# Eleven one-hot gathered columns in the two Chebyshev passes, and destination-row loading and filling split into two halves

A Trainium2 kernel in raw Bass, reviewed for correctness before it was run.

## The reference

~~~python
import numpy as np
import jax
import jax.numpy as jnp
def _softmax(x, axis=-1):
    return jax.nn.softmax(x, axis=axis)
def _gelu(x):
    return jax.nn.gelu(x, approximate=True)
def _silu(x):
    return jax.nn.silu(x)
def _sigmoid(x):
    return jax.nn.sigmoid(x)
def _layernorm(x, axis=-1, eps=1e-05):
    m = jnp.mean(x, axis=axis, keepdims=True)
    v = jnp.var(x, axis=axis, keepdims=True)
    return (x - m) / jnp.sqrt(v + eps)
def _scatter_add(tgt, idx, src, axis=0):
    return tgt.at[idx].add(src)
def _segment_sum(src, seg, n):
    return jax.ops.segment_sum(src, seg, n)
kernel_name = 'mk_gnn_resnorm_d4_gnn_r32_dc1c43'
def setup_inputs(seed: int=0):
    np.random.seed(seed)
    _w = jnp.asarray
    def _rec_inputs():
        import jax
        import jax.numpy as jnp
        _gk = jax.random.key(seed)
        x = -0.0009044 + 1 * jax.random.normal(jax.random.fold_in(_gk, 1), (3125, 32), jnp.float32)
        _s = jax.random.randint(jax.random.fold_in(_gk, 2), (25000,), 0, 3125, jnp.int32)
        _d = jax.random.randint(jax.random.fold_in(_gk, 3), (25000,), 0, 3125, jnp.int32)
        _loop = jnp.arange(3125, dtype=jnp.int32)
        src = jnp.concatenate([_s, _d, _loop])
        dst = jnp.concatenate([_d, _s, _loop])
        _o = jnp.argsort(dst, stable=True)
        src = src[_o]
        dst = dst[_o]
        edge_attr_2 = -5.09086e-05 + 0.577461 * jax.random.normal(jax.random.fold_in(_gk, 12), (53125, 2), jnp.float32)
        return (x, src, dst, edge_attr_2)
    x, src, dst, edge_attr_2 = _rec_inputs()
    def _L0_gnn_setup():
        import jax, jax.numpy as jnp
        import numpy as np
        N_NODES = 50000
        N_EDGES = 25000
        IN_FEATS = 32
        OUT_FEATS = 32
        NUM_HEADS = 4
        key = jax.random.key(seed)
        ks = jax.random.split(key, 12)
        H, F, IN = (NUM_HEADS, OUT_FEATS, IN_FEATS)
        h = jax.random.normal(ks[0], (N_NODES, IN), dtype=jnp.float32)
        src = jax.random.randint(ks[1], (N_EDGES,), 0, N_NODES, dtype=jnp.int64)
        dst = jax.random.randint(ks[2], (N_EDGES,), 0, N_NODES, dtype=jnp.int64)
        s = 0.1
        W_gat = jax.random.normal(ks[3], (IN, H * F), dtype=jnp.float32) * s
        attn_l = jax.random.normal(ks[4], (H, F), dtype=jnp.float32) * s
        attn_r = jax.random.normal(ks[5], (H, F), dtype=jnp.float32) * s
        W_ih = jax.random.normal(ks[6], (3 * F, H * F), dtype=jnp.float32) * s
        W_hh = jax.random.normal(ks[7], (3 * F, F), dtype=jnp.float32) * s
        b_ih = jax.random.normal(ks[8], (3 * F,), dtype=jnp.float32) * s
        b_hh = jax.random.normal(ks[9], (3 * F,), dtype=jnp.float32) * s
        return {'h': h, 'W_gat': W_gat, 'attn_l': attn_l, 'attn_r': attn_r, 'W_ih': W_ih, 'W_hh': W_hh, 'b_ih': b_ih, 'b_hh': b_hh, 'src': src, 'dst': dst}
    _L0_gnn_all = _L0_gnn_setup()
    _L0_gnn_in = {k: v for k, v in _L0_gnn_all.items() if k in ('W_gat', 'attn_l', 'attn_r', 'W_ih', 'W_hh', 'b_ih', 'b_hh')}
    del _L0_gnn_all
    def _L1_gnn_setup():
        import jax, jax.numpy as jnp
        import numpy as np
        N_NODES = 3125
        N_EDGES = 50000
        D = 32
        K = 3
        NEG_SLOPE = 0.2
        key = jax.random.key(seed)
        ks = jax.random.split(key, 10)
        s = 1.0 / np.sqrt(D)
        return {'u': jax.random.normal(ks[0], (N_NODES, D), jnp.float32), 'lambda_max': jnp.full((1,), 2.0, jnp.float32), 'edge_src': jax.random.randint(ks[1], (N_EDGES,), 0, N_NODES, jnp.int32), 'edge_dst': jax.random.randint(ks[2], (N_EDGES,), 0, N_NODES, jnp.int32), 'cheb_W': jax.random.normal(ks[3], (K * D, D), jnp.float32) * s, 'cheb_b': jnp.zeros((D,), jnp.float32), 'src_W': jax.random.normal(ks[4], (D, D), jnp.float32) * s, 'src_b': jnp.zeros((D,), jnp.float32), 'dst_W': jax.random.normal(ks[5], (D, D), jnp.float32) * s, 'dst_b': jnp.zeros((D,), jnp.float32), 'attn': jax.random.normal(ks[6], (1, D), jnp.float32) * s}
    _L1_gnn_all = _L1_gnn_setup()
    _L1_gnn_in = {k: v for k, v in _L1_gnn_all.items() if k in ('lambda_max', 'cheb_W', 'cheb_b', 'src_W', 'src_b', 'dst_W', 'dst_b', 'attn')}
    del _L1_gnn_all
    def _L2_gnn_setup():
        import jax, jax.numpy as jnp
        import numpy as np
        N_NODES = 50000
        N_EDGES = 50000
        F_IN = 32
        F_OUT = 32
        BASIS = (4, 4)
        def _tent_basis(u, n):
            centers = jnp.linspace(-1.0, 1.0, n, dtype=u.dtype)
            h = 2.0 / (n - 1)
            return jnp.maximum(0.0, 1.0 - jnp.abs(u[:, None] - centers[None, :]) / h)
        key = jax.random.key(seed)
        k1, k2, k3, k4, k5 = jax.random.split(key, 5)
        x = jax.random.normal(k1, (N_NODES, F_IN), dtype=jnp.float32)
        edge_attr = jax.random.uniform(k2, (N_EDGES, 2), dtype=jnp.float32, minval=-1.0, maxval=1.0)
        weight = jax.random.uniform(k3, (*BASIS, F_IN, F_OUT), dtype=jnp.float32, minval=-0.05, maxval=0.05)
        src = jax.random.randint(k4, (N_EDGES,), 0, N_NODES)
        tgt = jax.random.randint(k5, (N_EDGES,), 0, N_NODES)
        edge_index = jnp.stack([tgt, src], axis=0).astype(jnp.int64)
        return {'x': x, 'edge_attr': edge_attr, 'weight': weight, 'edge_index': edge_index}
    _L2_gnn_all = _L2_gnn_setup()
    _L2_gnn_in = {k: v for k, v in _L2_gnn_all.items() if k in ('weight',)}
    del _L2_gnn_all
    def _L3_gnn_setup():
        import jax, jax.numpy as jnp
        import numpy as np
        EPS = 1e-12
        def _agnn_conv(x, edge_index, beta):
            N = x.shape[0]
            loops = jnp.arange(N, dtype=edge_index.dtype)
            src = jnp.concatenate([edge_index[0], loops])
            dst = jnp.concatenate([edge_index[1], loops])
            norm = jnp.sqrt(jnp.sum(x * x, axis=-1, keepdims=True))
            x_norm = x / jnp.maximum(norm, EPS)
            alpha = beta[0] * jnp.sum(x_norm[dst] * x_norm[src], axis=-1)
            amax = jax.ops.segment_max(alpha, dst, num_segments=N)
            ex = jnp.exp(alpha - amax[dst])
            denom = jax.ops.segment_sum(ex, dst, num_segments=N)
            w = ex / jnp.maximum(denom[dst], EPS)
            out = jax.ops.segment_sum(w[:, None] * x[src], dst, num_segments=N)
            return out
        key = jax.random.key(seed)
        k1, k2 = jax.random.split(key)
        N, D, E = (50000, 32, 50000)
        x = jax.random.normal(k1, (N, D), dtype=jnp.float32)
        edge_index = jax.random.randint(k2, (2, E), 0, N, dtype=jnp.int64)
        beta = jnp.ones((1,), dtype=jnp.float32)
        return {'x': x, 'edge_index': edge_index, 'beta': beta}
    _L3_gnn_all = _L3_gnn_setup()
    _L3_gnn_in = {k: v for k, v in _L3_gnn_all.items() if k in ('beta',)}
    del _L3_gnn_all
    return {'x': x, 'src': src, 'dst': dst, 'edge_attr_2': edge_attr_2, 'L0_gnn_W_gat': _L0_gnn_in['W_gat'], 'L0_gnn_attn_l': _L0_gnn_in['attn_l'], 'L0_gnn_attn_r': _L0_gnn_in['attn_r'], 'L0_gnn_W_ih': _L0_gnn_in['W_ih'], 'L0_gnn_W_hh': _L0_gnn_in['W_hh'], 'L0_gnn_b_ih': _L0_gnn_in['b_ih'], 'L0_gnn_b_hh': _L0_gnn_in['b_hh'], 'L1_gnn_lambda_max': _L1_gnn_in['lambda_max'], 'L1_gnn_cheb_W': _L1_gnn_in['cheb_W'], 'L1_gnn_cheb_b': _L1_gnn_in['cheb_b'], 'L1_gnn_src_W': _L1_gnn_in['src_W'], 'L1_gnn_src_b': _L1_gnn_in['src_b'], 'L1_gnn_dst_W': _L1_gnn_in['dst_W'], 'L1_gnn_dst_b': _L1_gnn_in['dst_b'], 'L1_gnn_attn': _L1_gnn_in['attn'], 'L2_gnn_weight': _L2_gnn_in['weight'], 'L3_gnn_beta': _L3_gnn_in['beta']}
def reference(x, src, dst, edge_attr_2, L0_gnn_W_gat, L0_gnn_attn_l, L0_gnn_attn_r, L0_gnn_W_ih, L0_gnn_W_hh, L0_gnn_b_ih, L0_gnn_b_hh, L1_gnn_lambda_max, L1_gnn_cheb_W, L1_gnn_cheb_b, L1_gnn_src_W, L1_gnn_src_b, L1_gnn_dst_W, L1_gnn_dst_b, L1_gnn_attn, L2_gnn_weight, L3_gnn_beta):
    import jax
    import jax.numpy as jnp
    def _L0_gnn_ref(h, W_gat, attn_l, attn_r, W_ih, W_hh, b_ih, b_hh, src, dst):
        import jax, jax.numpy as jnp
        import numpy as np
        N_NODES = 50000
        N_EDGES = 25000
        IN_FEATS = 32
        OUT_FEATS = 32
        NUM_HEADS = 4
        N = h.shape[0]
        H, F = attn_l.shape
        feat = (h @ W_gat).reshape(N, H, F)
        el = jnp.einsum('nhf,hf->nh', feat, attn_l)
        er = jnp.einsum('nhf,hf->nh', feat, attn_r)
        e = jax.nn.leaky_relu(el[src] + er[dst], 0.2)
        emax = jax.ops.segment_max(e, dst, num_segments=N)
        ee = jnp.exp(e - emax[dst])
        denom = jax.ops.segment_sum(ee, dst, num_segments=N)
        alpha = ee / denom[dst]
        msg = feat[src] * alpha[:, :, None]
        agg = jax.ops.segment_sum(msg, dst, num_segments=N)
        x = agg.reshape(N, H * F)
        gi = x @ W_ih.T + b_ih
        gh = h @ W_hh.T + b_hh
        i_r, i_z, i_n = jnp.split(gi, 3, axis=1)
        h_r, h_z, h_n = jnp.split(gh, 3, axis=1)
        r = jax.nn.sigmoid(i_r + h_r)
        z = jax.nn.sigmoid(i_z + h_z)
        n = jnp.tanh(i_n + r * h_n)
        h_new = (1.0 - z) * n + z * h
        return jax.nn.elu(h_new)
    def _L1_gnn_ref(u, lambda_max, edge_src, edge_dst, cheb_W, cheb_b, src_W, src_b, dst_W, dst_b, attn):
        import jax, jax.numpy as jnp
        import numpy as np
        N_NODES = 3125
        N_EDGES = 50000
        D = 32
        K = 3
        NEG_SLOPE = 0.2
        N = u.shape[0]
        deg = jnp.zeros((N,), u.dtype).at[edge_dst].add(1.0)
        Dinv = jnp.clip(deg, 1.0, None) ** (-0.5)
        def unnL(x):
            m = (x * Dinv[:, None])[edge_src]
            agg = jax.ops.segment_sum(m, edge_dst, num_segments=N)
            return agg * Dinv[:, None]
        re_norm = 2.0 / lambda_max
        X0 = u
        Xt = [X0]
        X1 = X0
        if K > 1:
            h = unnL(X0)
            X1 = -re_norm * h + X0 * (re_norm - 1.0)
            Xt.append(X1)
        for _ in range(2, K):
            h = unnL(X1)
            Xi = -2.0 * re_norm * h + X1 * (2.0 * (re_norm - 1.0)) - X0
            Xt.append(Xi)
            X0, X1 = (X1, Xi)
        Xcat = jnp.concatenate(Xt, axis=1)
        hc = jax.nn.relu(Xcat @ cheb_W + cheb_b)
        H = attn.shape[0]
        fsrc = (hc @ src_W + src_b).reshape(N, H, -1)
        fdst = (hc @ dst_W + dst_b).reshape(N, H, -1)
        e = jax.nn.leaky_relu(fsrc[edge_src] + fdst[edge_dst], NEG_SLOPE)
        logits = jnp.einsum('ehd,hd->eh', e, attn)
        mx = jax.ops.segment_max(logits, edge_dst, num_segments=N)
        mx = jnp.where(jnp.isfinite(mx), mx, 0.0)
        ex = jnp.exp(logits - mx[edge_dst])
        den = jax.ops.segment_sum(ex, edge_dst, num_segments=N)
        a = ex / jnp.where(den > 0, den, 1.0)[edge_dst]
        msg = fsrc[edge_src] * a[:, :, None]
        out = jax.ops.segment_sum(msg, edge_dst, num_segments=N)
        return out.squeeze(1)
    def _L2_gnn_ref(x, edge_attr, weight, edge_index):
        import jax, jax.numpy as jnp
        import numpy as np
        N_NODES = 50000
        N_EDGES = 50000
        F_IN = 32
        F_OUT = 32
        BASIS = (4, 4)
        def _tent_basis(u, n):
            centers = jnp.linspace(-1.0, 1.0, n, dtype=u.dtype)
            h = 2.0 / (n - 1)
            return jnp.maximum(0.0, 1.0 - jnp.abs(u[:, None] - centers[None, :]) / h)
        k1, k2, f_in, f_out = weight.shape
        n_nodes = x.shape[0]
        bu = _tent_basis(edge_attr[:, 0], k1)
        bv = _tent_basis(edge_attr[:, 1], k2)
        basis = (bu[:, :, None] * bv[:, None, :]).reshape(-1, k1 * k2)
        xj = x[edge_index[1]]
        w2 = weight.reshape(k1 * k2, f_in, f_out)
        msg = basis[:, 0:1] * (xj @ w2[0])
        for k in range(1, k1 * k2):
            msg = msg + basis[:, k:k + 1] * (xj @ w2[k])
        out = jax.ops.segment_sum(msg, edge_index[0], num_segments=n_nodes)
        return out
    def _L3_gnn_ref(x, edge_index, beta):
        import jax, jax.numpy as jnp
        import numpy as np
        EPS = 1e-12
        def _agnn_conv(x, edge_index, beta):
            N = x.shape[0]
            loops = jnp.arange(N, dtype=edge_index.dtype)
            src = jnp.concatenate([edge_index[0], loops])
            dst = jnp.concatenate([edge_index[1], loops])
            norm = jnp.sqrt(jnp.sum(x * x, axis=-1, keepdims=True))
            x_norm = x / jnp.maximum(norm, EPS)
            alpha = beta[0] * jnp.sum(x_norm[dst] * x_norm[src], axis=-1)
            amax = jax.ops.segment_max(alpha, dst, num_segments=N)
            ex = jnp.exp(alpha - amax[dst])
            denom = jax.ops.segment_sum(ex, dst, num_segments=N)
            w = ex / jnp.maximum(denom[dst], EPS)
            out = jax.ops.segment_sum(w[:, None] * x[src], dst, num_segments=N)
            return out
        return x + jax.nn.relu(_agnn_conv(x, edge_index, beta))
    edge_index = jnp.stack([src, dst])
    x = _layernorm(x + _L0_gnn_ref(x, L0_gnn_W_gat, L0_gnn_attn_l, L0_gnn_attn_r, L0_gnn_W_ih, L0_gnn_W_hh, L0_gnn_b_ih, L0_gnn_b_hh, src, dst), axis=-1)
    x = _layernorm(x + _L1_gnn_ref(x, L1_gnn_lambda_max, src, dst, L1_gnn_cheb_W, L1_gnn_cheb_b, L1_gnn_src_W, L1_gnn_src_b, L1_gnn_dst_W, L1_gnn_dst_b, L1_gnn_attn), axis=-1)
    x = _layernorm(x + _L2_gnn_ref(x, edge_attr_2, L2_gnn_weight, edge_index), axis=-1)
    x = _layernorm(x + _L3_gnn_ref(x, edge_index, L3_gnn_beta), axis=-1)
    return x
_drawn_inputs = setup_inputs
def setup_inputs(seed=0):
    import zlib
    import numpy as np
    out = dict(_drawn_inputs(seed))
    spreads = {'L1_gnn_cheb_b': (0.0, 0.1), 'L1_gnn_src_b': (0.0, 0.1), 'L1_gnn_dst_b': (0.0, 0.8)}
    factors = {'L0_gnn_attn_l': 3.702, 'L0_gnn_attn_r': 8.0, 'L0_gnn_b_hh': 3.199}
    for name, (base, spread) in spreads.items():
        noise = np.random.default_rng([zlib.crc32(name.encode()), seed]).standard_normal(out[name].shape)
        drawn = base * np.exp(spread * noise) if base else spread * noise
        out[name] = jnp.asarray(drawn.astype(out[name].dtype))
    for name, factor in factors.items():
        out[name] = (out[name] * factor).astype(out[name].dtype)
    return out
~~~

## The kernel before

This version passed the check below.

Parts that the change does not touch are left out, as marked.

~~~python
from contextlib import ExitStack
import concourse.bass as bass
from concourse import mybir
F32 = mybir.dt.float32
I32 = mybir.dt.int32
BF16 = mybir.dt.bfloat16
F16 = mybir.dt.float16
ALU = mybir.AluOpType
ACT = mybir.ActivationFunctionType
X_AXIS = mybir.AxisListType.X
BIG = 1.0e30
TINY = 1.0e-30
SKIP = 1.0e6
LN_EPS = 1.0e-5
NORM_EPS = 1.0e-12
class Count:
    def __init__(self, n=0):
        self.n = n
        self.reg = None
        self.per = 0
    def up(self, k=1):
        self.n += k
        return self.at()
    def at(self, ahead=0):
        if self.reg is None:
            return self.n + ahead
        return self.reg * self.per + (self.n + ahead)
# ... lines 28 to 33 left out
def gnn_kernel(nc, x, src, dst, edge_attr, W_gat, attn_l, attn_r, W_ih, W_hh, b_ih, b_hh,
               lambda_max, cheb_W, cheb_b, src_W, src_b, dst_W, dst_b, attn, weight, beta, out):
    N, D = x.shape
    E = src.shape[0]
    H = attn_l.shape[0]
    P = 128
    NP = 125
    J = N // NP
    T = E // NP
    L = 25
    CH = T // L
    TURNS = (CH - 5) // 2
    HG = D + 1
    C0 = H * HG + H
    C1 = HG + 1
    W0 = D + 2 * H
    KV, KU = weight.shape[1], weight.shape[0]
    K2 = KU * KV
    CELLS = KU - 1
    CORNERS = 4
    YROW = CELLS * CELLS * CORNERS * D
    assert K2 * D == 512 and KU == KV == 4 and L == J and H * D == P
    assert N == NP * J and E == NP * T and T == CH * L and CH == 2 * TURNS + 5
    WIDTH = 2.0 / (KU - 1)
    assert KU == 4
    GT = 4
    GROUPS = [range(g, min(g + GT, J)) for g in range(0, J, GT)]
    MID = N // 2
    assert MID <= 2048
    BANK = 512
    LS = 5
    SLOTS = L // LS
    BLOCKS = J // LS
    ACT_HOT = [(c, t) for c in range(SLOTS) for t in range(LS) if t == 4]
    PE_COLS = {"gat": 8, "cheb0": 10, "cheb1": 10, "gatv2": 10, "agnn": 10}
    PE_MOST = max(PE_COLS.values())
    ACT_ROWS = {"gat": 2, "cheb0": 0, "cheb1": 0, "gatv2": 3, "agnn": 3}
    PG = 4
    SLOT = 16
    with ExitStack() as ctx:
        def sb(name, shape, dt=F32):
            return ctx.enter_context(nc.sbuf_tensor(name, shape, dt))
        def sem(name):
            return ctx.enter_context(nc.semaphore(name))
        def dram(name, shape, dt=F32):
            return nc.dram_tensor(name, shape, dt, kind="Internal").ap()
        tab0_dram = dram("tab0_dram", (N, W0))
        tab_cheb_dram = [dram("tab_cheb0_dram", (N, D)), dram("tab_cheb1_dram", (N, D))]
        tab_fsrc_dram = dram("tab_fsrc_dram", (N, D))
        tab_fdst_dram = dram("tab_fdst_dram", (N, D))
        tab_y_dram = dram("tab_y_dram", (N * CELLS * CELLS, CORNERS * D))
        cell_dram = dram("cell_dram", (E,), I32)
        srcT_dram = dram("srcT_dram", (T, NP), F16)
        tab_x3_dram = dram("tab_x3_dram", (N, HG))
        tab_xn_dram = dram("tab_xn_dram", (N, D))
        starts4_dram = dram("starts4_dram", (P * T, H))
        starts32_dram = dram("starts32_dram", (P * T, D))
        scan0_dram = dram("scan0_dram", (P * T, C0))
        scan1_dram = dram("scan1_dram", (P * T, C1))
        scanD_dram = dram("scanD_dram", (P * T, D))
        dst_i = sb("dst_i", [NP, T], I32)
        fence = sb("fence", [P, 2])
        same = sb("same", [NP, T])
        ident = sb("ident", [P, P])
        ones = sb("ones", [P, P])
# ... lines 99 to 118 left out
        scan = sb("scan", [P, 2, L * C0])
        edges_d = sb("edges_d", [P, T * D])
        samec = sb("samec", [NP, 2, L])
        brk = sb("brk", [NP, L])
# ... lines 123 to 133 left out
        X = sb("X", [NP, J, D])
# ... lines 135 to 142 left out
        rden = sb("rden", [NP, J, H])
        first_row = sb("first_row", [P, W0])
        attr = sb("attr", [NP, T, 2])
        src_f = sb("src_f", [NP, T])
# ... lines 147 to 167 left out
        w_spl = sb("w_spl", [D, K2, D])
        scal = sb("scal", [NP, 8])
        ps = ctx.enter_context(nc.psum_tensor("ps", [P, 8, 512], F32))
        consts_made = sem("consts_made")
        cleared = sem("cleared")
        scan_cleared = sem("scan_cleared")
        graph_loaded = sem("graph_loaded")
        x_loaded = sem("x_loaded")
        weights_loaded = sem("weights_loaded")
        starts4_cleared = sem("starts4_cleared")
        starts32_cleared = sem("starts32_cleared")
        vec_done = sem("vec_done")
        vec_for_pe = sem("vec_for_pe")
        pe_for_vec = sem("pe_for_vec")
        group_in_psum = sem("group_in_psum")
        group_copied = sem("group_copied")
        vec_for_act = sem("vec_for_act")
        act_for_vec = sem("act_for_vec")
        vec_for_sync = sem("vec_for_sync")
        vec_for_pool = sem("vec_for_pool")
        cells_made = sem("cells_made")
        cells_stored = sem("cells_stored")
        products_stored = [sem("products_stored0"), sem("products_stored1")]
        table_stored = sem("table_stored")
        dst_rows_in = [sem(f"dst_rows_in{i}") for i in range(5)]
        scattered = sem("scattered")
        first_in = sem("first_in")
        edges_in = sem("edges_in")
        local_in = sem("local_in")
        agg_in = [sem(f"agg_in{m}") for m in range(J // LS)]
        block_ready = sem("block_ready")
        idx_in = [sem("idx_in0"), sem("idx_in1")]
        rows_in = [sem("rows_in0"), sem("rows_in1")]
        srcT_made = sem("srcT_made")
        srcT_turned = sem("srcT_turned")
        srcT_ready = sem("srcT_ready")
        srcT_stored = sem("srcT_stored")
        src16_in = [sem("src16_in0"), sem("src16_in1")]
        source_hots_ready = sem("source_hots_ready")
        source_half_ready = sem("source_half_ready")
        source_act_ready = sem("source_act_ready")
        source_hots_used = sem("source_hots_used")
        parts_copied = sem("parts_copied")
        rows_gathered = sem("rows_gathered")
        rows_filled = sem("rows_filled")
        nodes16_made = sem("nodes16_made")
        fence_done = sem("fence_done")
        rows_used = sem("rows_used")
        keep_ready = sem("keep_ready")
        chunk_scanned = sem("chunk_scanned")
        rows_turned = sem("rows_turned")
        scan_stored = [sem("scan_stored0"), sem("scan_stored1")]
        slot_in = [sem(f"slot_in{c}") for c in range(SLOTS)]
        slot_idx_in = [sem(f"slot_idx_in{c}") for c in range(SLOTS)]
        slot_used = sem("slot_used")
# ... lines 223 to 231 left out
        cell_grid = cell_dram.rearrange("(p t) -> p t", t=T)
        def nodes(a):
            return a.rearrange("(p j) c -> p (j c)", j=J)
        def chunks(eng, counts, step, between=None):
            before = [c.n for c, per in counts]
            step(0, 0, 0)
            step(1, 1, L)
            if between:
                between()
            counts = [(c, c.n - n if per is None else per) for (c, per), n in zip(counts, before)]
            with eng.Fori(0, TURNS) as turn:
                for c, per in counts:
                    c.enter(turn, per)
                step(2, 0, turn * (2 * L) + 2 * L)
                step(3, 1, turn * (2 * L) + 3 * L)
            for c, per in counts:
                c.leave(TURNS)
            for k in range(CH - 3, CH):
                step(k, k % 2, k * L)
        PASSES = {
            "gat": (tab0_dram, W0, scan0_dram, C0, H),
            "cheb0": (tab_cheb_dram[0], D, scanD_dram, D, 0),
            "cheb1": (tab_cheb_dram[1], D, scanD_dram, D, 0),
            "gatv2": (tab_fsrc_dram, D, scan1_dram, C1, 1),
            "agnn": (tab_x3_dram, HG, scan1_dram, C1, 1),
        }
        ORDER = list(PASSES)
        GATHERED = {name: HG if name == "agnn" else D + H if name == "gat" else D for name in PASSES}
        STACKS = {D: stacks[0:3 * D, 0:D], HG: stacks[0:3 * HG, D:D + HG],
                  D + H: stacks[0:3 * (D + H), D + HG:2 * D + HG + H]}
        def table_parts(name):
            w = GATHERED[name]
            return nodes16[:, :].bitcast(BF16)[:, 0:J * 3 * w].rearrange("p (j c) -> p j c", j=J)
        def flat2(t):
            return t[0:NP, :, :].rearrange("p a b -> p (a b)")
        def source_hots(name):
            if name == "gat":
                lots = [flat2(agg), flat2(aggn), bigT[0:NP, :], edges_d[0:NP, T * H + 3 * H * HG * L:],
                        flat2(work), flat2(work2), flat2(prod)]
            elif name in ("cheb0", "cheb1"):
                lots = [edges_d[0:NP, :], flat2(agg), flat2(work), flat2(work2)]
            else:
                lots = [flat2(agg), flat2(aggn), smallT[0:NP, :], scan[0:NP, 0, L * C1:], scan[0:NP, 1, L * C1:],
                        flat2(work), flat2(work2)]
            n = PE_COLS[name] * NP
            cut = [a.bitcast(BF16)[:, i * n:(i + 1) * n] for a in lots for i in range(2 * a.shape[1] // n)]
            return cut[0:J]
        def banks(name, b):
            n = PE_COLS[name]
            return [(3 * b + i, a, min(PG, n - a)) for i, a in enumerate(range(0, n, PG))]
        def scan_views(name):
            C = max(PASSES[name][4], 0) * HG or D
            free = edges_d[0:NP, T * H:] if name == "gat" else bigT[0:NP, :]
            z = [free[:, b * C * L:(b + 1) * C * L].rearrange("p (c t) -> p c t", t=L) for b in range(2)]
            return z, free[:, 2 * C * L:3 * C * L].rearrange("p (c t) -> p c t", t=L), C
        staged = edges_d[0:NP, 0:2 * LS * YROW].rearrange("p (b j c) -> p b j c", b=2, j=LS)
        slots = edges_d[:, 0:SLOTS * LS * CORNERS * D].rearrange("p (s c) -> p s c", s=SLOTS)
        at = 2 * LS * YROW
        basis = edges_d[0:NP, at:at + T * CORNERS].rearrange("p (t k) -> p t k", k=CORNERS)
        tents = bigT[0:NP, 0:4 * T].rearrange("p (d a t) -> p d a t", d=2, a=2)
        free = aggn[:, :, :].rearrange("p j c -> p (j c)")
# ... lines 293 to 296 left out
        NA = N + N % 2
        def lay(t, at, count):
            return [t.bitcast(BF16)[0:NP, at + i * NA:at + i * NA + N] for i in range(count)]
        hots = [lay(scan[:, :, :].rearrange("p b c -> p (b c)"), 0, 4) + lay(bigT[:, :], 0, 1),
                lay(edges_d[:, :], 2 * SLOTS * LS * CORNERS * D, LS)]
        half_hot = lay(agg[:, :, :].rearrange("p j c -> p (j c)"), SLOTS * LS * 3 * D, 1)[0]
        assert 2 * SLOTS * LS * CORNERS * D + LS * NA <= 2 * at
        HOT_LAG = [1, 3] + [2] * (SLOTS - 2)
        assert SLOTS % 2 == 1
        with nc.Block() as block:
            @block.sync
            def _(sp):
# ... lines 309 to 317 left out
                    (w_ih[:, :], W_ih),
                    (w_hh[:, :], W_hh),
                    (b_row[D:D + 1, 0:3 * D], b_ih.rearrange("(a n) -> a n", a=1)),
                    (b_row[D:D + 1, 3 * D:6 * D], b_hh.rearrange("(a n) -> a n", a=1)),
                    (w_cheb[0:3 * D, :], cheb_W),
                    (w_cheb[3 * D:3 * D + 1, :], cheb_b.rearrange("(a n) -> a n", a=1)),
                    (w_sd[0:D, 0:D], src_W),
                    (w_sd[0:D, D:2 * D], dst_W),
                    (w_sd[D:D + 1, 0:D], src_b.rearrange("(a n) -> a n", a=1)),
                    (w_sd[D:D + 1, D:2 * D], dst_b.rearrange("(a n) -> a n", a=1)),
                    (att1[:, :], attn.rearrange("h f -> (h f)").partition_broadcast(NP)),
                    (scal[:, 0:1], lambda_max.partition_broadcast(NP)),
                    (scal[:, 1:2], beta.partition_broadcast(NP)),
                    (attr[:, :, :].rearrange("p t c -> p (t c)"), edge_attr.rearrange("(p t) c -> p (t c)", t=T)),
                ]:
                    sp.dma_start(t, a).then_inc(weights_loaded, SLOT)
                for u in range(KU):
                    sp.dma_start(w_spl[:, u * KV:(u + 1) * KV, :], weight[u].rearrange("v f o -> f v o"))\
                        .then_inc(weights_loaded, SLOT)
                sp.wait_ge(scan_cleared, 1)
                sp.dma_start(starts4_dram.rearrange("(p t) c -> p (t c)", t=T), scan[:, 0, 0:T * H])\
                    .then_inc(starts4_cleared, SLOT)
                def store_table(a, t):
                    sp.wait_ge(vec_for_sync, vec_sync.up())
                    sp.dma_start(nodes(a), t).then_inc(table_stored, SLOT)
                def load_edges(a, width, lots):
                    sp.wait_ge(scattered, lots * SLOT)
                    sp.dma_start(edges_d[:, 0:T * width], a.rearrange("(p t) c -> p (t c)", t=T))\
                        .then_inc(edges_in, SLOT)
                def clear_starts():
                    sp.wait_ge(dst_rows_in[J // LS - 1], LS * SLOT)
                    whole = scan[:, :, :].rearrange("p b c -> p (b c)")
                    flat = starts32_dram.rearrange("(p t) c -> p (t c)", t=T)
                    for a in range(0, T * D, 2 * L * C0):
                        sp.dma_start(flat[:, a:a + 2 * L * C0], whole).then_inc(starts32_cleared, SLOT)
                hots_n = Count()
                def run_pass(name, between=None):
                    table, width, scan_dram, C, heads = PASSES[name]
                    grid = scan_dram.rearrange("(p t) c -> p (t c)", t=T)
                    def load_sources(k, b, t0):
                        if hots_n.n and k == 0:
                            sp.wait_ge(source_hots_used, hots_n.at())
                        if k >= 2:
                            sp.wait_ge(source_hots_used, hots_n.at(-BLOCKS))
                        hots_n.up(BLOCKS)
                        n = PE_COLS[name]
                        sp.dma_start(src16[0:NP, b, 0:n * NP], srcT_dram[bass.ds(t0 + L - n, n), :]
                                     .rearrange("t p -> (t p)").partition_broadcast(NP)).then_inc(src16_in[b], SLOT)
                    def step(k, b, t0):
                        if gathered[b].n or k >= 2:
                            sp.wait_ge(rows_in[b], gathered[b].at())
                        sp.dma_start(idx[0:NP, b, :], src_grid[:, bass.ds(t0, L)]).then_inc(idx_in[b], SLOT)
                        gathered[b].up(SLOT * (L - PE_COLS[name]))
                        if k < CH - 1:
                            load_sources(k + 1, 1 - b, t0 + L)
                        if name == "gat" and k == 0:
                            clear_starts()
                        if k >= 2:
                            store(b, t0 - 2 * L)
                    def store(b, t0):
                        sp.wait_ge(rows_turned, scanned.up())
                        sp.dma_start(grid[:, bass.ds(t0 * C, L * C)], scan[:, b, 0:L * C])\
                            .then_inc(scan_stored[b], SLOT)
                    load_sources(0, 0, 0)
# ... lines 382 to 388 left out
                TP = T // 5
# ... lines 390 to 392 left out
                sp.wait_ge(srcT_stored, SLOT)
                run_pass("gat", lambda: load_edges(starts4_dram, H, J))
                store_table(tab_cheb_dram[0], tabf[0:NP, 0:J * D])
                run_pass("cheb0")
                store_table(tab_cheb_dram[1], tabf[0:NP, 0:J * D])
                run_pass("cheb1")
                store_table(tab_fsrc_dram, tabf[0:NP, 0:J * D])
                store_table(tab_fdst_dram, scatf[0:NP, :])
                run_pass("gatv2", lambda: load_edges(starts32_dram, D, 2 * J + 3))
                for g in range(J // LS):
                    tiles = (g + 1) * LS
# ... lines 404 to 424 left out
                store_table(tab_xn_dram, scatf[0:NP, :])
                run_pass("agnn", lambda: load_edges(starts32_dram, D, 3 * J + 4))
                for j in range(0, J, LS):
                    sp.wait_ge(vec_for_sync, vec_sync.up())
# ... lines 429 to 436 left out
            def _(pool):
# ... lines 438 to 459 left out
                ]:
                    pool.affine_select(t[:, :], ones[:, :], [[st, P]], op, 0.0, base=base,
                                       channel_multiplier=cm).then_inc(consts_made, 1)
                for i, (t, value) in enumerate((
                                 (w_agg[:, :], 0.0), (w_gatBD[:, :], 0.0), (w_x[:, :], 0.0),
                                 (smallT[D:D + 1, :], 1.0), (scat[:, :, :], 0.0), (mended[:, :], 0.0))):
# ... lines 466 to 477 left out
                def run_pass(name):
                    table, width, scan_dram, C, heads = PASSES[name]
                    n = ORDER.index(name)
                    def step(k, b, t0):
                        pool.wait_ge(idx_in[b], loaded[b].up(SLOT))
                        if k >= 2:
# ... lines 484 to 488 left out
                        fences.up()
                        for t in range(L - PE_COLS[name]):
                            gather(rows[:, b, t * width:(t + 1) * width], table, idx[:, b, t:t + 1], rows_in[b])
                    chunks(pool, [(loaded[0], SLOT), (loaded[1], SLOT), (used, 2), (fences, 2)], step)
                    used.up(2)
# ... lines 494 to 502 left out
                for j in range(J):
                    gather(edges_d[:, j * T:(j + 1) * T].bitcast(I32), dst_grid, row_of[:, j:j + 1],
                           dst_rows_in[j // LS])
                pool.wait_ge(table_stored, tables.up(SLOT))
                gather(first_row[:, 0:W0], tab0_dram, first_i[:, 0:1], first_in)
                pool.wait_ge(vec_for_pool, vec_pool.up())
                pool.wait_ge(starts4_cleared, SLOT)
                scatter_starts(starts4_dram, H)
                run_pass("gat")
                for name in ("cheb0", "cheb1"):
                    pool.wait_ge(table_stored, tables.up(SLOT))
                    run_pass(name)
                pool.wait_ge(vec_for_sync, 5)
                scatter_starts(starts32_dram, D)
                pool.wait_ge(table_stored, tables.up(2 * SLOT))
                gather(first_row[:, 0:D], tab_fdst_dram, first_i[:, 0:1], first_in)
                run_pass("gatv2")
                pool.iota(nodes16[:, :], [[1, N]], base=-MID, channel_multiplier=0,
# ... lines 521 to 555 left out
            def _(pe):
# ... lines 557 to 571 left out
                def gather_rows(name):
                    w = GATHERED[name]
                    hots_, table_ = source_hots(name), table_parts(name)
                    def sum_parts(b, first):
                        if not first:
                            pe.wait_ge(rows_filled, filled.at())
                        pe.wait_ge(parts_copied, filled.up())
                        for i in range(PE_COLS[name]):
                            ins = pe.matmul(ps[0:NP, 6 + b, i * w:(i + 1) * w], three[0:3 * w, i * NP:(i + 1) * NP],
                                            STACKS[w], start=True, stop=True)
                        ins.then_inc(rows_gathered, 1)
                    def step(k, b, t0):
                        if filled.n and k == 0:
                            pe.wait_ge(rows_filled, filled.at())
                        if k >= 2:
                            pe.wait_ge(parts_copied, filled.at())
                        for m in range(BLOCKS):
                            pe.wait_ge(source_hots_ready, hots_n.up())
# ... lines 590 to 660 left out
                TP = T // 5
# ... lines 662 to 722 left out
            def _(act):
# ... lines 724 to 739 left out
                def copy_gathered(k, b, name):
                    width, w, n = PASSES[name][1], GATHERED[name], PE_COLS[name]
                    if filled.n or k >= 1:
                        act.wait_ge(rows_gathered, filled.at())
                    act.wait_ge(source_hots_used, hots_n.up(BLOCKS))
                    for bank, a, cols in banks(name, b):
# ... lines 746 to 748 left out
                    if filled.n and k == 0:
                        act.wait_ge(rows_used, filled.at())
                    if k >= 2:
                        act.wait_ge(rows_used, filled.at(-1))
                    act.wait_ge(rows_gathered, filled.up())
                    nc.scalar.activation(
                        rows[0:NP, b, (L - n) * width:L * width].rearrange("p (t c) -> p t c", c=width)[:, :, 0:w],
# ... lines 756 to 797 left out
                def softmax_pass(name, tables):
                    table, width, scan_dram, C, heads = PASSES[name]
                    z, keep, n = scan_views(name)
                    def step(k, b, t0):
                        gathered[b].up(SLOT * (L - PE_COLS[name]))
                        apply(ACT.Exp, rw[:, b, :, 0:heads, :])
# ... lines 804 to 820 left out
                def sum_pass(name, tables):
                    z, keep, n = scan_views(name)
                    def step(k, b, t0):
                        act.wait_ge(rows_in[b], gathered[b].up(SLOT * (L - PE_COLS[name])))
                        act.wait_ge(rows_filled, filled.at())
                        nc.scalar.activation(z[b], rows[0:NP, b, 0:L * D].rearrange("p (t c) -> p c t", c=D),
                                             ACT.Copy).then_inc(rows_used, 1)
# ... lines 828 to 919 left out
                apply(ACT.Sqrt, nodew[:, 7, :])
                softmax_pass("agnn", 7)
                for j in range(0, J, LS):
                    apply(ACT.Exp, nodew[:, 0:2, j:j + LS])
                    apply(ACT.Sqrt, nodew[:, 7, j:j + LS])
            @block.vector
            def _(vec):
# ... lines 927 to 929 left out
                scanned = Count()
                edges_n, first_n, local_n, agg_n = Count(), Count(), Count(), Count()
                CUM, PREV, DEG, SOME, DINV, DSOME, MEAN, RSTD, RN, ROW, CNT, TMP, SELF = range(13)
                ALL = slice(0, J)
                BLOCK_OF = [slice(m * LS, (m + 1) * LS) for m in range(J // LS)]
                def per_node(slot, js=ALL):
                    return nodew[:, slot, js]
                def over(a, n):
                    return a.unsqueeze(len(a.shape)).broadcast_to(list(a.shape) + [n])
                hots_n, filled = Count(), Count()
                src16_n = [Count(), Count()]
                making = {"row": J, "last": J}
                def start_hots(k, b, name):
                    making.update(row=0 if k < CH else J, b=b, hots=source_hots(name), n=PE_COLS[name] * NP,
                                  last=J - ACT_ROWS[name])
                    if k < CH:
# ... lines 946 to 956 left out
                def settle():
                    more_hots()
                    vec.wait_ge(vec_done, own.up())
                vec.memset(same[:, 0:1], 0.0).then_inc(vec_done, 1)
                settle()
                vec.wait_ge(graph_loaded, SLOT)
# ... lines 963 to 971 left out
                ins.then_inc(vec_for_pe, 1)
                vec.tensor_tensor(same[:, 1:T], dst_i[:, 1:T], dst_i[:, 0:T - 1], ALU.is_equal)
                vec.wait_ge(pe_for_vec, pe_n.up())
                firsts, lasts = ps[0:NP, 4, 0:NP], ps[0:NP, 4, NP:2 * NP]
                vec.scalar_tensor_tensor(carry_qp[:, :], firsts, ends[:, 1:2], before_qp[0:NP, 0:NP],
                                         ALU.is_equal, ALU.mult)
                vec.scalar_tensor_tensor(carry_pq[:, :], lasts, ends[:, 0:1], before_pq[0:NP, 0:NP],
                                         ALU.is_equal, ALU.mult)
                upto = edges_d[0:NP, 0:J * NP].rearrange("p (j q) -> p j q", j=J)
                vec.tensor_tensor(upto, over(node_f[:, :], NP), firsts.unsqueeze(1).broadcast_to([NP, J, NP]),
                                  ALU.is_ge).then_inc(vec_done, 1)
# ... lines 983 to 1026 left out
                TP = T // 5
# ... lines 1028 to 1035 left out
                vec.tensor_copy(tab[0:NP, :, D:W0], lr).then_inc(vec_for_sync, 1)
                flat = work[:, :, :].rearrange("p j c -> p (j c)")[:, 0:T]
                vec.tensor_scalar(flat, dst_i[:, :], ends[:, 0:1], None, ALU.is_equal).then_inc(vec_done, 1)
                settle()
                vec.tensor_reduce(ends[:, 2:3], flat, X_AXIS, ALU.add).then_inc(vec_done, 1)
                settle()
                vec.scalar_tensor_tensor(ends[:, 3:4], ends[:, 2:3], -1.0, base_f[:, :], ALU.add, ALU.add)\
# ... lines 1043 to 1046 left out
                for j in range(J):
                    if j % LS == 0:
                        vec.wait_ge(dst_rows_in[j // LS], LS * SLOT)
                    there = edges_d[0:NP, j * T:(j + 1) * T]
                    ins = vec.tensor_scalar(there, there.bitcast(I32), node_f[:, j:j + 1], 0.0, ALU.is_le, ALU.add,
                                            accum_out=nodew[:, CNT, j:j + 1])
                ins.then_inc(vec_done, 1)
                settle()
                vec.scalar_tensor_tensor(per_node(CUM), per_node(ROW), float(T), per_node(CNT), ALU.mult, ALU.add)\
                    .then_inc(vec_for_pe, 1)
                vec.wait_ge(vec_for_pe, 4)
                vec.tensor_copy(nodew[:, PREV, 1:J], nodew[:, CUM, 0:J - 1])
                vec.wait_ge(pe_for_vec, pe_n.up())
                vec.tensor_copy(nodew[:, PREV, 0:1], ps[0:NP, 4, 2 * NP:2 * NP + 1]).then_inc(vec_done, 1)
                settle()
                vec.tensor_tensor(per_node(DEG), per_node(CUM), per_node(PREV), ALU.subtract).then_inc(vec_done, 1)
                settle()
                vec.tensor_scalar(per_node(CNT), per_node(CUM), -1.0, 0.0, ALU.add, ALU.max)
                vec.tensor_scalar(per_node(SOME), per_node(DEG), 1.0, None, ALU.min)
                vec.tensor_scalar(per_node(DINV), per_node(DEG), 1.0, None, ALU.max).then_inc(vec_for_act, 1)
                vec.wait_ge(vec_for_act, 1)
                vec.tensor_scalar(per_node(TMP), per_node(SOME), -SKIP, SKIP, ALU.mult, ALU.add).then_inc(vec_done, 1)
                settle()
                vec.tensor_tensor(per_node(TMP), per_node(TMP), per_node(PREV), ALU.add).then_inc(vec_done, 1)
                settle()
                vec.tensor_copy(end_i[0:NP, :], per_node(CNT))
                vec.tensor_copy(start_i[0:NP, :], per_node(TMP)).then_inc(vec_for_pool, 1)
                vec.wait_ge(act_for_vec, act_n.up())
                vec.reciprocal(per_node(DINV), per_node(DINV)).then_inc(vec_done, 1)
                settle()
                vec.tensor_tensor(per_node(DSOME), per_node(DINV), per_node(SOME), ALU.mult)
                def fill_edges(width, at, filled=vec_done):
                    ed = edges_d[0:NP, 0:T * width].rearrange("p (t c) -> p t c", c=width)
                    vec.wait_ge(edges_in, edges_n.up(SLOT))
                    vec.wait_ge(first_in, first_n.up(SLOT))
                    vec.tensor_copy(ed[:, 0, :], first_row[0:NP, at:at + width]).then_inc(vec_done, 1)
                    settle()
                    for c in range(width):
                        ins = vec.tensor_tensor_scan(ed[:, :, c], same[:, :], ed[:, :, c], 0.0, ALU.mult, ALU.add)
                    ins.then_inc(filled, 1)
                    if filled is vec_done:
                        settle()
                def begin_pass(name, table_, stores):
                    w = GATHERED[name]
                    rest = bigT[0:NP, 0:J * w] if name == "gat" else scan[0:NP, 1, 0:J * w]
                    rest = rest.rearrange("p (j c) -> p j c", j=J)
                    high, mid, low = (table_parts(name)[:, :, i * w:(i + 1) * w] for i in range(3))
                    vec.wait_ge(vec_for_sync, stores)
                    vec.tensor_copy(high, table_).then_inc(vec_done, 1)
                    settle()
                    vec.tensor_tensor(rest, table_, high, ALU.subtract).then_inc(vec_done, 1)
                    settle()
                    vec.tensor_copy(mid, rest).then_inc(vec_done, 1)
                    settle()
                    vec.tensor_tensor(rest, rest, mid, ALU.subtract).then_inc(vec_done, 1)
                    settle()
                    vec.tensor_copy(low, rest).then_inc(vec_done, 1)
                    settle()
                    for k in range(2):
                        making["first"] = name == "gat" and k == 0
                        start_hots(k, k, name)
                        more_hots(J)
                HOT_COUNTS = [(hots_n, 2 * BLOCKS), (filled, 2), (src16_n[0], SLOT), (src16_n[1], SLOT)]
                def start_scans(name):
                    z, keep, n = scan_views(name)
                    vec.memset(z[1][:, :, L - 1:L], 0.0)
                    vec.memset(keep[:, :, 0:1], 0.0)
                    vec.memset(mrun[:, 1, :, L:L + 1], -BIG).then_inc(vec_done, 1)
                    settle()
                def scan_chunk(z, keep, b):
                    flat = z[b].rearrange("p c t -> p (c t)")
                    vec.tensor_tensor_scan(flat, keep.rearrange("p c t -> p (c t)"), flat, 0.0,
                                           ALU.mult, ALU.add).then_inc(chunk_scanned, 1)
                    scanned.up()
                def softmax_pass(name, logits):
                    table, width, scan_dram, C, heads = PASSES[name]
                    z, keep, n = scan_views(name)
                    start_scans(name)
                    def step(k, b, t0):
                        r = rows[0:NP, b, 0:L * width].rearrange("p (t w) -> p t w", w=width)
                        vec.wait_ge(rows_in[b], gathered[b].up(SLOT * (L - PE_COLS[name])))
                        vec.wait_ge(rows_filled, filled.up())
                        start_hots(k + 2, b, name)
                        vec.tensor_scalar(brk[:, :], same[:, bass.ds(t0, L)], -1.0, BIG, ALU.add, ALU.mult)
                        logits(r, t0)
                        vec.tensor_copy(mrun[:, b, 0:heads, 0:1], mrun[:, 1 - b, 0:heads, L:L + 1])
                        for h in range(heads):
# ... lines 1134 to 1213 left out
                def sum_pass(name):
                    z, keep, n = scan_views(name)
                    start_scans(name)
                    def step(k, b, t0):
                        vec.tensor_scalar(samec[:, b, :], same[:, bass.ds(t0, L)], 1.0, None, ALU.mult)\
                            .then_inc(vec_for_act, 1)
                        gathered[b].up(SLOT * (L - PE_COLS[name]))
                        filled.up()
                        start_hots(k + 2, b, name)
                        more_hots(2 * LS)
# ... lines 1224 to 1268 left out
                fill_edges(H, D + H)
                def gat_logits(r, t0):
                    ed = edges_d[0:NP, bass.ds(t0 * H, L * H)].rearrange("p (t h) -> p h t", h=H)
                    vec.tensor_tensor(logit[:, :, :], r[:, :, D:D + H].rearrange("p t h -> p h t"), ed, ALU.add)\
# ... lines 1273 to 1337 left out
                fill_edges(D, 0)
                def gatv2_logits(r, t0):
                    ed = edges_d[0:NP, bass.ds(t0 * D, L * D)].rearrange("p (t c) -> p t c", c=D)
                    vec.tensor_tensor(prod[:, :, :], r, ed, ALU.add).then_inc(vec_done, 1)
                    settle()
                    vec.scalar_tensor_tensor(prod[:, :, :], prod[:, :, :], 0.2, prod[:, :, :], ALU.mult, ALU.max)\
# ... lines 1344 to 1391 left out
                hot_used = Count()
                def spline_turn(t0, first):
                    if not first:
                        vec.wait_ge(onehot_ready, made.at())
# ... lines 1396 to 1476 left out
                fill_edges(D, 0)
                def agnn_logits(r, t0):
                    ed = edges_d[0:NP, bass.ds(t0 * D, L * D)].rearrange("p (t c) -> p t c", c=D)
                    vec.tensor_tensor(prod[:, :, :], r[:, :, 0:D], ed, ALU.mult).then_inc(vec_done, 1)
                    settle()
                    vec.tensor_reduce(logit[:, 0, :], prod[:, :, :], X_AXIS, ALU.add).then_inc(vec_done, 1)
# ... lines 1483 to 1518 left out
_INS = ["x", "src", "dst", "edge_attr_2", "L0_gnn_W_gat", "L0_gnn_attn_l", "L0_gnn_attn_r", "L0_gnn_W_ih",
# ... lines 1520 to 1522 left out
def kernel(**inputs):
# ... lines 1524 to 1529 left out
    for name in _INS:
        a = np.ascontiguousarray(inputs[name])
        arrays[f"in_{name}"] = a
        args.append(nc.dram_tensor(f"in_{name}", a.shape, mb.dt.from_np(a.dtype), kind="ExternalInput").ap())
    shape = inputs["x"].shape
    out = nc.dram_tensor("out", shape, mb.dt.float32, kind="ExternalOutput").ap()
# ... lines 1536 to 1539 left out
~~~

## The change

The change moves one more of the 25 columns of each chunk, in both Chebyshev passes, from Pool's indirect gathers to the TensorE one-hot matmuls. It also cuts the load of the scattered destination rows into two DMAs with one semaphore each. VectorE can then scan-fill the first half of `edges_d` while the second half is still arriving. The second half's scan starts from the last value of the first.

~~~diff
--- before.py
+++ after.py
@@ -64,9 +64,9 @@
     LS = 5
     SLOTS = L // LS
     BLOCKS = J // LS
     ACT_HOT = [(c, t) for c in range(SLOTS) for t in range(LS) if t == 4]
-    PE_COLS = {"gat": 8, "cheb0": 10, "cheb1": 10, "gatv2": 10, "agnn": 10}
+    PE_COLS = {"gat": 8, "cheb0": 11, "cheb1": 11, "gatv2": 10, "agnn": 10}
     PE_MOST = max(PE_COLS.values())
     ACT_ROWS = {"gat": 2, "cheb0": 0, "cheb1": 0, "gatv2": 3, "agnn": 3}
     PG = 4
     SLOT = 16
@@ -191,9 +191,9 @@
         table_stored = sem("table_stored")
         dst_rows_in = [sem(f"dst_rows_in{i}") for i in range(5)]
         scattered = sem("scattered")
         first_in = sem("first_in")
-        edges_in = sem("edges_in")
+        edges_in = [sem("edges_in0"), sem("edges_in1")]
         local_in = sem("local_in")
         agg_in = [sem(f"agg_in{m}") for m in range(J // LS)]
         block_ready = sem("block_ready")
         idx_in = [sem("idx_in0"), sem("idx_in1")]
@@ -255,8 +255,9 @@
             "gatv2": (tab_fsrc_dram, D, scan1_dram, C1, 1),
             "agnn": (tab_x3_dram, HG, scan1_dram, C1, 1),
         }
         ORDER = list(PASSES)
+        FILLS = [(0, T // 2), (T // 2, T)]
         GATHERED = {name: HG if name == "agnn" else D + H if name == "gat" else D for name in PASSES}
         STACKS = {D: stacks[0:3 * D, 0:D], HG: stacks[0:3 * HG, D:D + HG],
                   D + H: stacks[0:3 * (D + H), D + HG:2 * D + HG + H]}
         def table_parts(name):
@@ -341,10 +342,12 @@
                     sp.wait_ge(vec_for_sync, vec_sync.up())
                     sp.dma_start(nodes(a), t).then_inc(table_stored, SLOT)
                 def load_edges(a, width, lots):
                     sp.wait_ge(scattered, lots * SLOT)
-                    sp.dma_start(edges_d[:, 0:T * width], a.rearrange("(p t) c -> p (t c)", t=T))\
-                        .then_inc(edges_in, SLOT)
+                    flat = a.rearrange("(p t) c -> p (t c)", t=T)
+                    for i, (t0, t1) in enumerate(FILLS):
+                        sp.dma_start(edges_d[:, t0 * width:t1 * width], flat[:, t0 * width:t1 * width])\
+                            .then_inc(edges_in[i], SLOT)
                 def clear_starts():
                     sp.wait_ge(dst_rows_in[J // LS - 1], LS * SLOT)
                     whole = scan[:, :, :].rearrange("p b c -> p (b c)")
                     flat = starts32_dram.rearrange("(p t) c -> p (t c)", t=T)
@@ -1074,18 +1077,21 @@
                 vec.wait_ge(act_for_vec, act_n.up())
                 vec.reciprocal(per_node(DINV), per_node(DINV)).then_inc(vec_done, 1)
                 settle()
                 vec.tensor_tensor(per_node(DSOME), per_node(DINV), per_node(SOME), ALU.mult)
-                def fill_edges(width, at, filled=vec_done):
+                def fill_edges(width, at):
                     ed = edges_d[0:NP, 0:T * width].rearrange("p (t c) -> p t c", c=width)
-                    vec.wait_ge(edges_in, edges_n.up(SLOT))
                     vec.wait_ge(first_in, first_n.up(SLOT))
-                    vec.tensor_copy(ed[:, 0, :], first_row[0:NP, at:at + width]).then_inc(vec_done, 1)
-                    settle()
-                    for c in range(width):
-                        ins = vec.tensor_tensor_scan(ed[:, :, c], same[:, :], ed[:, :, c], 0.0, ALU.mult, ALU.add)
-                    ins.then_inc(filled, 1)
-                    if filled is vec_done:
+                    edges_n.up(SLOT)
+                    for i, (t0, t1) in enumerate(FILLS):
+                        vec.wait_ge(edges_in[i], edges_n.at())
+                        if i == 0:
+                            vec.tensor_copy(ed[:, 0, :], first_row[0:NP, at:at + width]).then_inc(vec_done, 1)
+                            settle()
+                        for c in range(width):
+                            ins = vec.tensor_tensor_scan(ed[:, t0:t1, c], same[:, t0:t1], ed[:, t0:t1, c],
+                                                         ed[:, t0 - 1, c:c + 1] if i else 0.0, ALU.mult, ALU.add)
+                        ins.then_inc(vec_done, 1)
                         settle()
                 def begin_pass(name, table_, stores):
                     w = GATHERED[name]
                     rest = bigT[0:NP, 0:J * w] if name == "gat" else scan[0:NP, 1, 0:J * w]
~~~

## The check

The check is the build for the chip, then a run in the instruction-level simulator with its race detector on. The run must end, and the outputs must be finite and agree with the reference within bounds. The ways it can end:

A. it passes
B. a data race: two accesses to the same memory (SBUF, PSUM or DRAM) that nothing orders, a PSUM bank conflict among them
C. a semaphore race: a wait that different increments can meet, or an increment or clear that is not ordered with a wait and can change what the wait sees
D. deadlock or hang: instructions wait on each other for ever, whether the build finds the cycle, the simulator stops, or the run times out
E. NaN or inf turns up in an output or on the way
F. wrong values: finite, but they differ from the reference by more than the check allows
G. a read of memory that was never written or still holds another tile's data, or an access out of bounds
H. the build refuses the kernel: no space, an operand or instruction that the hardware rules do not allow, or a check of the builder such as low-precision accumulation
I. the chip stops the program with an error

## The review, before the run

Sizes: N=3125, D=32, NP=125, J=25, T=425, L=25, CH=17. `FILLS` is (0,212) and (212,425).

**Hot storage at 11 columns.** This is the riskiest place. In `source_hots`, n = 11·125 = 1375 bf16.
- `edges_d` holds 27200 bf16, giving 19 rows.
- `agg`'s declaration is not shown. The `half_hot` layout needs about 5525 bf16 in it, which already gives 4.
- `work` and `work2`, at J·D fp32 (1600 bf16), give one each. The sum is 25 = J, exactly enough.

At 10 columns `edges_d` gave 21 and `agg` the other 4, so `work` and `work2` were listed but never touched. Now rows 23 and 24 live there. A value kept in either across a Chebyshev pass would be overwritten. The list leaves out `aggn`, the likely home of the terms that must survive, and names `work` and `work2` as free. The other passes already use both.

Reuse after the pass is ordered. The last scan needs ACT's copy, which needs `rows_gathered`. PE raises that after the one-hot matmuls, so a later write to `work` follows PE's reads. Before the pass, `begin_pass` settles several times before the first hot is written.

**PSUM.** `banks` gives column counts 4, 4, 3, so at most 500 fp32 in a bank, over banks 0 to 5. `sum_parts` writes up to 11·32 = 352 columns of bank 6+b. Both fit.

**Odd width.** 1375 is odd, so some hots start 2 bytes past a word. The same holds for `src16[:, 1]` if it is sized by `PE_MOST`. The Trainium skill's SBUF page asks only for element alignment, so bf16 and fp16 operands are legal. Neighbouring hots do not share bytes. The likely cost is VectorE's packed mode.

**Space.** `PE_MOST` becomes 11. If `src16` and `three` are sized by it, they grow by about 500 and 250 bytes per partition. The declarations are not shown. A rough sum of the visible buffers leaves some kilobytes, so this is a small risk.

**Gather counts.** Pool issues `range(L - PE_COLS[name])`, now 14 gathers or 224 increments. SP, ACT and VectorE count `SLOT * (L - PE_COLS[name])` wherever the code is visible. ACT fills `(L - n) * width` onward, so columns 0–13 and 14–24 cover `rows` with no gap. `load_sources` reads t0+14 to t0+24, in bounds.

**Split semaphores.** Each `load_edges` adds 16 to `edges_in[0]` and 16 to `edges_in[1]`. `fill_edges` raises `edges_n` once per call and waits for that value on both: 16, 32, 48 over three fills. Each semaphore has one DMA per fill, so no partial counts mix. Both DMAs follow the same `scattered` wait and are issued back to back. Neither depends on the fill, so there is no new cycle.

**Overlap of DMA and scan.** While the second DMA lands in `[212*width, 425*width)`, VectorE touches only columns below `212*width`. The ranges are disjoint. The second half is read only after `vec.wait_ge(edges_in[i], edges_n.at())`. In the gat pass, hots and scan views start at or above `T*H`, past both halves.

**Carry.** The second half's initial value is `ed[:, t0 - 1, c:c + 1]`, column 211. The first half's scans wrote it, and `settle()` after the last scan orders the read. It lies outside the second output range. It is an fp32 [125,1] operand in the same partitions, a pointer scalar, which the skill's VectorE page names for this instruction. `same[:, 0]` is 0, so the first half may start at 0.0. The recurrence and its order of rounding are unchanged.

**vec_done.** There are three increments and three settles per fill, so `own` stays in step. The visible callers pass no `filled` argument, so dropping it is harmless.

Least trusted: `work` and `work2` as live hot storage in the Chebyshev passes.

A 79%, B 5%, C 1%, D 2%, E 1%, F 5%, G 1%, H 6%, I 0%.
Forecast: A.

## The result

The version passed the check.

## Why

The pass rests on four places.

**One-hot storage.** Eleven columns make a row of `PE_COLS[name] * NP` = 1375 bf16. `edges_d` is `[P, T * D]`, so it holds 27200 bf16 and gives 19 rows. The layout of `half_hot` needs 2400 + 3125 = 5525 bf16 in `agg`, which is at least 4 rows. If `agg` gives exactly 4, `work` and `work2` must supply the last two.

At ten columns the same sums give 21 + 4 = 25, so those two buffers may never have been reached in these passes before. They can be reused after a Chebyshev pass because the last scan depends on ACT's copy, which waits on `rows_gathered`, and PE raises that after its one-hot matmuls.

At twelve columns `edges_d` gives 18 rows and 5525 bf16 of `agg` give 3. If `agg` holds no fourth row, `work` and `work2` would have to supply four. `return cut[0:J]` does not check the length, so a short list would go unnoticed there. Twelve columns were not run.

**Division of the columns.** Visible Pool, SP, ACT and VectorE code all uses `L - PE_COLS[name]`, now 14 gathers and 224 increments per chunk. ACT fills `rows` from column 14, where Pool stops. A literal 15 left in the count of SP, ACT or VectorE would have made that engine, in this pass or a later one, wait for a count that never comes.

In PSUM, `banks` gives three banks of 4, 4 and 3 columns, and `sum_parts` uses 352 of 512 columns. Thirteen columns would need a fourth bank and run into the next buffer's `3 * b`.

**Two loads, two semaphores.** Each call of `load_edges` adds 16 to `edges_in[0]` and 16 to `edges_in[1]`. `edges_n.up(SLOT)` runs once per fill, so both waits ask for 16, 32 and 48 over the gat, gatv2 and agnn fills.

With one shared semaphore and the first wait at 16, engine completions of the second DMA could have filled the count before the first half had landed. Raising `edges_n` inside the loop would have made the second wait of the first fill ask for 32, when only 16 had been posted.

While the second DMA is landing, the scans touch only `t0:t1` of the first half, so the ranges are disjoint.

**The carry at the seam.** The second half starts from `ed[:, t0 - 1, c:c + 1]`, column 211, just written by the first half. `ins.then_inc(vec_done, 1)` and `settle()` stand inside the loop over `FILLS`, so the scalar is read after the write is complete. With the settle only after the loop, the wait on `edges_in[1]` would still stand there, but that read would have had no wait on the write before it. Such a scalar has been measured stale when the very next instruction reads it, and right after one intervening instruction; here `width - 1` other scans lie between, but no wait would state the order.

An initial value of 0.0 in both halves would lose the destination value of any segment that crosses column 212. In `edges_d` the fault would be finite and confined to the edges of such a segment from column 212 on; the attention sums would carry it further.

The result covers both parts of the change together; neither was run alone. The declarations of `agg`, `work`, `work2`, `src16` and `three` are left out. So the exact distribution of the 25 rows and the SBUF left over are not known; the pass shows only that the build and the values were good.

## On a chip

A simulator pass does not show whether the change saves time on the chip; no timing is shown. At an odd count of 1375, every second one-hot row cut from a buffer starts 2 bytes past a 4-byte boundary. That meets the element-alignment rule on the Trainium skill's SBUF page, but the cases it lists as measured there do not include VectorE writes to SBUF or TensorE reads at such starts.

## The review in hindsight

The forecast was right. Two counts decided it: "The sum is 25 = J, exactly enough" for the one-hot rows, and "16, 32, 48 over three fills" for the split semaphores. The carry was closed by a line as well: the settle between the halves, and column 211 outside the second output range.

There are two real, small flaws. "`work` and `work2`, at J·D fp32 (1600 bf16), give one each" is stated as a fact, but their declarations are left out. The one visible use that bounds `work`, `[:, 0:T]`, proves only 425 fp32, or 850 bf16, which is less than one row of 1375. The size should have been marked as inferred, and so should "Now rows 23 and 24 live there", which needs `agg` to give exactly 4 rows.

"A rough sum of the visible buffers leaves some kilobytes" also gives a result without the sum, while the buffers that grow are not shown. The 6% left on H reflects that uncertainty fairly.

The place of least trust was well chosen. It is where a margin shrank and where `cut[0:J]` would not report a shortage.

## What to carry to other kernels

When a tuning constant sets the width of items packed into borrowed buffers, recount how many whole items each buffer gives and find out which buffers come into use for the first time. When one load becomes two in flight and the first part is waited for alone, give each its own semaphore and count its value over every call. When a scan is split, check that the second part starts from the first part's last value and that a wait on the completion of that write stands between the write and that read.
